# A change to a kernel

A Trainium2 kernel in Tile. Each change is traced through the code before it is run; then its result is given, and at the end why.

## The reference

~~~python
import numpy as np
import jax
import jax.numpy as jnp
def _softmax(x, axis=-1):
    return jax.nn.softmax(x, axis=axis)
def _gelu(x):
    return jax.nn.gelu(x, approximate=True)
def _silu(x):
    return jax.nn.silu(x)
def _sigmoid(x):
    return jax.nn.sigmoid(x)
def _layernorm(x, axis=-1, eps=1e-05):
    m = jnp.mean(x, axis=axis, keepdims=True)
    v = jnp.var(x, axis=axis, keepdims=True)
    return (x - m) / jnp.sqrt(v + eps)
def _scatter_add(tgt, idx, src, axis=0):
    return tgt.at[idx].add(src)
def _segment_sum(src, seg, n):
    return jax.ops.segment_sum(src, seg, n)
kernel_name = 'mk_prb_d1_jaxref_r4_9d34b8'
def setup_inputs(seed: int=0):
    np.random.seed(seed)
    _w = jnp.asarray
    def _L0_attn_setup():
        import jax, jax.numpy as jnp
        import numpy as np
        B, L, C, H, W = (4, 1024, 256, 16, 128)
        D = C // H
        STRIDE = W // 2
        def _local_attention(x, w_qkv, b_qkv, w_out, b_out):
            b, l, c = x.shape
            pad = -l % W
            x = jnp.pad(x, ((0, 0), (0, pad), (0, 0)))
            lp = l + pad
            qkv = (x @ w_qkv + b_qkv).reshape(b, lp, 3, H, D).transpose(2, 0, 3, 1, 4)
            q, k, v = (qkv[0], qkv[1], qkv[2])
            nw = (lp - W) // STRIDE + 1
            idx = jnp.arange(nw)[:, None] * STRIDE + jnp.arange(W)[None, :]
            qw = q[:, :, idx, :]
            kw = k[:, :, idx, :]
            vw = v[:, :, idx, :]
            scores = jnp.einsum('bhnqd,bhnkd->bhnqk', qw, kw) / jnp.sqrt(jnp.float32(D))
            probs = jax.nn.softmax(scores, axis=-1)
            ow = jnp.einsum('bhnqk,bhnkd->bhnqd', probs, vw)
            o = ow.transpose(0, 2, 3, 1, 4).reshape(b, nw * W, c)
            o = o @ w_out + b_out
            return o[:, :l, :]
        key = jax.random.key(seed)
        k0, k1, k2 = jax.random.split(key, 3)
        s = 0.02
        return {'x': jax.random.normal(k0, (B, L, C), jnp.float32), 'w_qkv': jax.random.normal(k1, (C, 3 * C), jnp.float32) * s, 'b_qkv': jnp.zeros((3 * C,), jnp.float32), 'w_out': jax.random.normal(k2, (C, C), jnp.float32) * s, 'b_out': jnp.zeros((C,), jnp.float32)}
    _L0_attn_in = _L0_attn_setup()
    def _L0_ffn_setup():
        import jax, jax.numpy as jnp
        import numpy as np
        TOP_K = 2
        key = jax.random.key(seed)
        k1, k2, k3, k4 = jax.random.split(key, 4)
        B, T, D, H, E = (2, 512, 256, 512, 8)
        x = jax.random.normal(k1, (B, T, D), dtype=jnp.float32)
        w12 = jax.random.normal(k2, (E, 2 * H, D), dtype=jnp.float32) * D ** (-0.5)
        w3 = jax.random.normal(k3, (E, D, H), dtype=jnp.float32) * H ** (-0.5)
        gate_w = jax.random.normal(k4, (E, D), dtype=jnp.float32) * D ** (-0.5)
        return {'x': x, 'w12': w12, 'w3': w3, 'gate_w': gate_w}
    _L0_ffn_in = _L0_ffn_setup()
    _d = {'L0_attn_x': _L0_attn_in['x'], 'L0_attn_w_qkv': _L0_attn_in['w_qkv'], 'L0_attn_b_qkv': _L0_attn_in['b_qkv'], 'L0_attn_w_out': _L0_attn_in['w_out'], 'L0_attn_b_out': _L0_attn_in['b_out'], 'L0_ffn_w12': _L0_ffn_in['w12'], 'L0_ffn_w3': _L0_ffn_in['w3'], 'L0_ffn_gate_w': _L0_ffn_in['gate_w']}
    _x0 = _d['L0_attn_x']
    _d['L0_attn_x'] = jax.random.normal(jax.random.fold_in(jax.random.key(seed), 1), (8, 512, 256), dtype=_x0.dtype)
    del _x0
    return _d
def reference(L0_attn_x, L0_attn_w_qkv, L0_attn_b_qkv, L0_attn_w_out, L0_attn_b_out, L0_ffn_w12, L0_ffn_w3, L0_ffn_gate_w):
    def _L0_attn_ref(x, w_qkv, b_qkv, w_out, b_out):
        import jax, jax.numpy as jnp
        import numpy as np
        B, L, C, H, W = (4, 1024, 256, 16, 128)
        D = C // H
        STRIDE = W // 2
        def _local_attention(x, w_qkv, b_qkv, w_out, b_out):
            b, l, c = x.shape
            pad = -l % W
            x = jnp.pad(x, ((0, 0), (0, pad), (0, 0)))
            lp = l + pad
            qkv = (x @ w_qkv + b_qkv).reshape(b, lp, 3, H, D).transpose(2, 0, 3, 1, 4)
            q, k, v = (qkv[0], qkv[1], qkv[2])
            nw = (lp - W) // STRIDE + 1
            idx = jnp.arange(nw)[:, None] * STRIDE + jnp.arange(W)[None, :]
            qw = q[:, :, idx, :]
            kw = k[:, :, idx, :]
            vw = v[:, :, idx, :]
            scores = jnp.einsum('bhnqd,bhnkd->bhnqk', qw, kw) / jnp.sqrt(jnp.float32(D))
            probs = jax.nn.softmax(scores, axis=-1)
            ow = jnp.einsum('bhnqk,bhnkd->bhnqd', probs, vw)
            o = ow.transpose(0, 2, 3, 1, 4).reshape(b, nw * W, c)
            o = o @ w_out + b_out
            return o[:, :l, :]
        return _local_attention(x, w_qkv, b_qkv, w_out, b_out)
    def _L0_ffn_ref(x, w12, w3, gate_w):
        import jax, jax.numpy as jnp
        import numpy as np
        TOP_K = 2
        E = gate_w.shape[0]
        H = w3.shape[-1]
        scores = jnp.einsum('btd,ed->bte', x, gate_w)
        topk_scores, topk_idx = jax.lax.top_k(scores, TOP_K)
        topk_probs = jax.nn.softmax(topk_scores, axis=-1)
        total_probs = jnp.sum(jax.nn.one_hot(topk_idx, E, dtype=topk_probs.dtype) * topk_probs[..., None], axis=-2)
        h12 = jnp.einsum('btd,ehd->bteh', x, w12)
        h1, h2 = (h12[..., :H], h12[..., H:])
        hidden = jax.nn.silu(h1) * h2
        expert_out = jnp.einsum('bteh,edh->bted', hidden, w3)
        y = jnp.sum(total_probs[..., None] * expert_out, axis=-2)
        return y
    x = L0_attn_x
    xn = _layernorm(x, axis=-1)
    x = x + _L0_attn_ref(xn, L0_attn_w_qkv, L0_attn_b_qkv, L0_attn_w_out, L0_attn_b_out) + _L0_ffn_ref(xn, L0_ffn_w12, L0_ffn_w3, L0_ffn_gate_w)
    return x
_drawn_inputs = setup_inputs
def setup_inputs(seed=0):
    import zlib
    import numpy as np
    out = dict(_drawn_inputs(seed))
    spreads = {'L0_attn_b_qkv': (0.0, 0.285), 'L0_attn_b_out': (0.0, 0.1)}
    factors = {'L0_attn_w_qkv': 7.014}
    for name, (base, spread) in spreads.items():
        noise = np.random.default_rng([zlib.crc32(name.encode()), seed]).standard_normal(out[name].shape)
        drawn = base * np.exp(spread * noise) if base else spread * noise
        out[name] = jnp.asarray(drawn.astype(out[name].dtype))
    for name, factor in factors.items():
        out[name] = (out[name] * factor).astype(out[name].dtype)
    return out
~~~

## The kernel

This version passes the check below.

~~~python
from contextlib import ExitStack
import concourse.bass as bass
import concourse.tile as tile
from concourse import mybir
from concourse.masks import make_identity
from concourse._compat import with_exitstack
F32 = mybir.dt.float32
AF = mybir.ActivationFunctionType
ALU = mybir.AluOpType
AX = mybir.AxisListType
PSUM = bass.MemoryType.PSUM
P = 128
B, L, C = 8, 512, 256
HEADS, D = 16, 16
W, STRIDE = 128, 64
NWIN = L // W
LQ = (NWIN - 1) * STRIDE + W
E, FF = 8, 512
KC = C // P
FC = FF // P
NT = L // P
HP = 32
NJ = P // HP
NG = HEADS // NJ
VW = 18
EPS = 1e-5
MASKED = -1e38
@with_exitstack
def tile_attn_moe_block(
    ctx: ExitStack,
    tc: tile.TileContext,
    x: bass.AP,
    w_qk: bass.AP,
    b_qk: bass.AP,
    w_v: bass.AP,
    b_v: bass.AP,
    w_out: bass.AP,
    b_out: bass.AP,
    w12t: bass.AP,
    w3t: bass.AP,
    gate_wt: bass.AP,
    out: bass.AP,
):
    nc = tc.nc
    const = ctx.enter_context(tc.tile_pool(name="const", bufs=1))
    res = ctx.enter_context(tc.tile_pool(name="res", bufs=1))
    wpool = ctx.enter_context(tc.tile_pool(name="w", bufs=2))
    lnp = ctx.enter_context(tc.tile_pool(name="ln", bufs=2))
    small = ctx.enter_context(tc.tile_pool(name="small", bufs=2))
    ffn = ctx.enter_context(tc.tile_pool(name="ffn", bufs=2))
    att = ctx.enter_context(tc.tile_pool(name="att", bufs=2))
    ps_h = ctx.enter_context(tc.tile_pool(name="ps_h", bufs=3, space=PSUM))
    ps_y = ctx.enter_context(tc.tile_pool(name="ps_y", bufs=2, space=PSUM))
    ps_s = ctx.enter_context(tc.tile_pool(name="ps_s", bufs=2, space=PSUM))
    ps_m = ctx.enter_context(tc.tile_pool(name="ps_m", bufs=1, space=PSUM))
    acc = [res.tile([P, NT, C], F32, tag=f"acc{b}", name=f"acc{b}") for b in range(B)]
    xnT = [res.tile([P, KC, L], F32, tag=f"xnT{b}", name=f"xnT{b}") for b in range(B)]
    prob = [res.tile([P, NT, E], F32, tag=f"prob{b}", name=f"prob{b}") for b in range(B)]
    def load_x(b):
        nc.sync.dma_start(out=acc[b], in_=x[b].rearrange("(t p) c -> p t c", p=P))
    def load_expert(e):
        w12 = wpool.tile([P, KC, 2 * FF], F32, tag="w12", name=f"w12_{e}")
        nc.sync.dma_start(out=w12, in_=w12t[e].rearrange("(k p) h -> p k h", p=P))
        w3 = wpool.tile([P, FC, C], F32, tag="w3", name=f"w3_{e}")
        nc.sync.dma_start(out=w3, in_=w3t[e].rearrange("(k p) c -> p k c", p=P))
        return w12, w3
    load_x(0)
    gw = const.tile([P, KC, E], F32, name="gw")
    nc.gpsimd.dma_start(out=gw, in_=gate_wt.rearrange("(k p) e -> p k e", p=P))
    experts = [load_expert(0)]
    load_x(1)
    wqk = const.tile([P, KC, 2, NG, P], F32, name="wqk")
    nc.gpsimd.dma_start(
        out=wqk, in_=w_qk.rearrange("(k p) s g m -> p k s g m", p=P)
    )
    wv = const.tile([P, KC, HEADS * VW], F32, name="wv")
    nc.gpsimd.dma_start(out=wv, in_=w_v.rearrange("(k p) m -> p k m", p=P))
    wo = const.tile([P, KC, C], F32, name="wo")
    nc.gpsimd.dma_start(out=wo, in_=w_out.rearrange("(k p) c -> p k c", p=P))
    bqk = const.tile([P, 2 * NG], F32, name="bqk")
    nc.gpsimd.dma_start(out=bqk, in_=b_qk)
    bv = const.tile([P, HEADS * VW], F32, name="bv")
    nc.gpsimd.dma_start(out=bv, in_=b_v.partition_broadcast(P))
    bo = const.tile([P, C], F32, name="bo")
    nc.gpsimd.dma_start(out=bo, in_=b_out.partition_broadcast(P))
    for b in range(2, B):
        load_x(b)
    ident = const.tile([P, P], F32, name="ident")
    make_identity(nc, ident)
    eps = const.tile([P, 1], F32, name="eps")
    nc.gpsimd.memset(eps, EPS)
    order = const.tile([P, E], F32, name="order")
    for e in range(E):
        nc.gpsimd.memset(order[:, e : e + 1], float(e - E))
    order_b = order.unsqueeze(1).to_broadcast([P, NT, E])
    mpads = []
    for i in range(2):
        mpad = const.tile([P, NG, P], F32, tag=f"mpad{i}", name=f"mpad{i}")
        nc.gpsimd.memset(mpad, 0.0)
        mpads.append(mpad)
    def over_e(t):
        return t.unsqueeze(2).to_broadcast([P, NT, E])
    def first_best(s, tag):
        m = small.tile([P, NT], F32, tag=f"m{tag}", name=f"m{tag}")
        nc.vector.tensor_reduce(m, s, AX.X, ALU.max)
        hit = small.tile([P, NT, E], F32, tag="hit", name="hit")
        nc.vector.tensor_tensor(hit, s, over_e(m), ALU.is_ge)
        nc.vector.tensor_tensor(hit, hit, order_b, ALU.mult)
        first = small.tile([P, NT], F32, tag="first", name="first")
        nc.vector.tensor_reduce(first, hit, AX.X, ALU.min)
        one = small.tile([P, NT, E], F32, tag=f"one{tag}", name=f"one{tag}")
        nc.vector.tensor_tensor(one, order_b, over_e(first), ALU.is_equal)
        return m, one
    def prologue(b):
        mv = small.tile([P, NT, 2], F32, tag="mv", name="mv")
        for t in range(NT):
            st = small.tile([P, 6], F32, tag="st", name="st")
            nc.vector.bn_stats(st, acc[b][:, t, :])
            nc.vector.bn_aggr(mv[:, t, :], st)
        rstd = small.tile([P, NT], F32, tag="rstd", name="rstd")
        nc.scalar.activation(rstd, mv[:, :, 1], AF.Sqrt, bias=eps)
        nc.vector.reciprocal(rstd, rstd)
        xn = lnp.tile([P, NT, C], F32, tag="xn", name="xn")
        for t in range(NT):
            nc.vector.tensor_scalar(
                xn[:, t, :],
                acc[b][:, t, :],
                mv[:, t, 0:1],
                rstd[:, t : t + 1],
                ALU.subtract,
                ALU.mult,
            )
        nc.gpsimd.tensor_tensor(
            acc[b], acc[b], bo.unsqueeze(1).to_broadcast([P, NT, C]), ALU.add
        )
        for k in range(KC):
            pt = ps_s.tile([P, L], F32, tag="s", name="pt")
            for t in range(NT):
                nc.tensor.transpose(
                    pt[:, t * P : (t + 1) * P], xn[:, t, k * P : (k + 1) * P], ident
                )
            nc.scalar.copy(xnT[b][:, k, :], pt)
        pg = ps_m.tile([P, 512], F32, tag="m", name="pg")
        for t in range(NT):
            for k in range(KC):
                nc.tensor.matmul(
                    pg[:, t * E : (t + 1) * E],
                    xnT[b][:, k, t * P : (t + 1) * P],
                    gw[:, k, :],
                    start=(k == 0),
                    stop=(k == KC - 1),
                )
        s = small.tile([P, NT, E], F32, tag="score", name="score")
        nc.vector.tensor_copy(s.rearrange("p t e -> p (t e)"), pg[:, : NT * E])
        m1, one1 = first_best(s, "a")
        rest = small.tile([P, NT, E], F32, tag="rest", name="rest")
        nc.vector.scalar_tensor_tensor(rest, one1, MASKED, s, ALU.mult, ALU.add)
        m2, one2 = first_best(rest, "b")
        p2 = small.tile([P, NT], F32, tag="p2", name="p2")
        nc.vector.tensor_tensor(p2, m2, m1, ALU.subtract)
        nc.scalar.activation(p2, p2, AF.Exp)
        p1 = small.tile([P, NT], F32, tag="p1", name="p1")
        nc.vector.tensor_scalar(p1, p2, 1.0, None, ALU.add)
        nc.vector.reciprocal(p1, p1)
        nc.vector.tensor_tensor(p2, p2, p1, ALU.mult)
        nc.vector.tensor_tensor(one1, one1, over_e(p1), ALU.mult)
        nc.vector.tensor_tensor(one2, one2, over_e(p2), ALU.mult)
        nc.vector.tensor_tensor(prob[b], one1, one2, ALU.add)
    def attention():
        for b in range(B):
            qT = att.tile([P, NG, LQ], F32, tag="qT", name=f"qT{b}")
            kT = att.tile([P, NG, LQ], F32, tag="kT", name=f"kT{b}")
            for g in range(NG):
                for side, dst in ((0, qT), (1, kT)):
                    pq = ps_m.tile([P, 512], F32, tag="m", name="pq")
                    for k in range(KC):
                        nc.tensor.matmul(
                            pq[:, :LQ],
                            wqk[:, k, side, g, :],
                            xnT[b][:, k, :LQ],
                            start=(k == 0),
                            stop=(k == KC - 1),
                        )
                    bias = bqk[:, side * NG + g : side * NG + g + 1]
                    if side == 0:
                        nc.vector.tensor_scalar(
                            dst[:, g, :], pq[:, :LQ], bias, D**-0.5, ALU.add, ALU.mult
                        )
                    else:
                        nc.scalar.activation(
                            dst[:, g, :], pq[:, :LQ], AF.Identity, bias=bias
                        )
                    yield
            for n in range(NWIN):
                yield from window(b, n, qT, kT)
    def window(b, n, qT, kT):
        w0 = n * STRIDE
        pv = ps_m.tile([P, 512], F32, tag="m", name="pval")
        for k in range(KC):
            nc.tensor.matmul(
                pv[:, : HEADS * VW],
                xnT[b][:, k, w0 : w0 + W],
                wv[:, k, :],
                start=(k == 0),
                stop=(k == KC - 1),
            )
        v = att.tile([P, HEADS, VW], F32, tag="v", name="v")
        nc.vector.tensor_tensor(
            v.rearrange("p h d -> p (h d)"), pv[:, : HEADS * VW], bv, ALU.add
        )
        yield
        mpad = mpads[n % 2]
        for j in range(NJ):
            rows = slice(j * HP, (j + 1) * HP)
            sc = ps_s.tile([P, NG, W], F32, tag="s", name="sc")
            for g in range(NG):
                nc.tensor.matmul(
                    sc[:, g, :],
                    qT[rows, g, w0 : w0 + W],
                    kT[rows, g, w0 : w0 + W],
                    start=True,
                    stop=True,
                )
            nc.vector.tensor_reduce(
                mpad[:, :, j * HP + D], sc, AX.X, ALU.max, negate=True
            )
            yield
        pm = ps_m.tile([P, 512], F32, tag="m", name="pm")
        for g in range(NG):
            nc.tensor.transpose(pm[:, g * P : (g + 1) * P], mpad[:, g, :], ident)
        qa = att.tile([P, NG, W], F32, tag="qa", name="qa")
        nc.vector.tensor_tensor(
            qa, pm.rearrange("p (g q) -> p g q", g=NG), qT[:, :, w0 : w0 + W], ALU.add
        )
        yield
        pr = att.tile([P, NJ, NG, W], F32, tag="pr", name="pr")
        for j in range(NJ):
            rows = slice(j * HP, (j + 1) * HP)
            st = ps_s.tile([P, NG, W], F32, tag="s", name="scT")
            for g in range(NG):
                nc.tensor.matmul(
                    st[:, g, :],
                    kT[rows, g, w0 : w0 + W],
                    qa[rows, g, :],
                    start=True,
                    stop=True,
                )
            nc.scalar.activation(pr[:, j, :, :], st, AF.Exp)
            yield
        po = ps_m.tile([P, 512], F32, tag="m", name="po")
        pw = po[:, : HEADS * VW].rearrange("p (h d) -> p h d", h=HEADS)
        for j in range(NJ):
            for g in range(NG):
                h = g * NJ + j
                nc.tensor.matmul(
                    pw[:, h, :], pr[:, j, g, :], v[:, h, :], start=True, stop=True
                )
        rden = att.tile([P, HEADS], F32, tag="rden", name="rden")
        nc.vector.reciprocal(rden, pw[:, :, D])
        o = att.tile([P, HEADS, D], F32, tag="o", name="o")
        nc.vector.tensor_tensor(
            o, pw[:, :, :D], rden.unsqueeze(2).to_broadcast([P, HEADS, D]), ALU.mult
        )
        yield
        pt = ps_m.tile([P, 512], F32, tag="m", name="pot")
        of = o.rearrange("p h d -> p (h d)")
        for k in range(KC):
            nc.tensor.transpose(
                pt[:, k * P : (k + 1) * P], of[:, k * P : (k + 1) * P], ident
            )
        oT = att.tile([P, KC, W], F32, tag="oT", name="oT")
        nc.scalar.copy(oT.rearrange("p k q -> p (k q)"), pt[:, : KC * W])
        yield
        pp = ps_m.tile([P, 512], F32, tag="m", name="pp")
        for k in range(KC):
            nc.tensor.matmul(
                pp[:, :C], oT[:, k, :], wo[:, k, :], start=(k == 0), stop=(k == KC - 1)
            )
        nc.vector.tensor_tensor(acc[b][:, n, :], pp[:, :C], acc[b][:, n, :], ALU.add)
        yield
    def hidden(w12, b, f, hid):
        ph = []
        for half in range(2):
            p = ps_h.tile([P, L], F32, tag="h", name=f"h{half + 1}")
            col = half * FF + f * P
            for k in range(KC):
                nc.tensor.matmul(
                    p,
                    w12[:, k, col : col + P],
                    xnT[b][:, k, :],
                    start=(k == 0),
                    stop=(k == KC - 1),
                )
            ph.append(p)
        s = ffn.tile([P, L], F32, tag="silu", name="silu", bufs=3)
        nc.scalar.activation(s, ph[0], AF.Silu)
        nc.vector.tensor_tensor(hid[:, f, :], ph[1], s, ALU.mult)
    def project(w3, e, b, t, hid):
        p = ps_y.tile([P, C], F32, tag="y", name="y")
        for f in range(FC):
            nc.tensor.matmul(
                p,
                hid[:, f, t * P : (t + 1) * P],
                w3[:, f, :],
                start=(f == 0),
                stop=(f == FC - 1),
            )
        nc.vector.scalar_tensor_tensor(
            acc[b][:, t, :],
            p,
            prob[b][:, t, e : e + 1],
            acc[b][:, t, :],
            ALU.mult,
            ALU.add,
        )
    def store(b):
        nc.sync.dma_start(out=out[b].rearrange("(t p) c -> p t c", p=P), in_=acc[b])
    prologue(0)
    prologue(1)
    stages = attention()
    units = [(e, b) for e in range(E) for b in range(B)]
    before = None
    for e, b in [*units, (None, None)]:
        if e is not None:
            if b == 0 and e + 1 < E:
                experts.append(load_expert(e + 1))
            hid = ffn.tile([P, FC, L], F32, tag="hid", name=f"hid_{e}_{b}")
            if e == 0 and b + 2 < B:
                prologue(b + 2)
        for i in range(FC):
            if e is not None:
                hidden(experts[e][0], b, i, hid)
                next(stages, None)
            if before is not None:
                pe, pb, phid = before
                project(experts[pe][1], pe, pb, i, phid)
                next(stages, None)
        if before is not None and before[0] == E - 1:
            store(before[1])
        before = (e, b, hid) if e is not None else None
    for _ in stages:
        raise AssertionError("attention must end among the experts")
def kernel(
    L0_attn_x,
    L0_attn_w_qkv,
    L0_attn_b_qkv,
    L0_attn_w_out,
    L0_attn_b_out,
    L0_ffn_w12,
    L0_ffn_w3,
    L0_ffn_gate_w,
):
    import numpy as np
    import concourse.bacc as bacc
    from concourse.bass_utils import run_bass_kernel_spmd
    w_qkv = np.asarray(L0_attn_w_qkv).reshape(C, 3, HEADS, D)
    b_qkv = np.asarray(L0_attn_b_qkv).reshape(3, HEADS, D)
    f32 = np.float32
    w_qk = np.zeros((C, 2, HEADS, HP), f32)
    w_qk[..., :D] = w_qkv[:, :2]
    b_qk = np.zeros((2, HEADS, HP), f32)
    b_qk[..., :D] = b_qkv[:2]
    b_qk[1, :, D] = 1.0
    w_v = np.zeros((C, HEADS, VW), f32)
    w_v[..., :D] = w_qkv[:, 2]
    b_v = np.zeros((HEADS, VW), f32)
    b_v[..., :D] = b_qkv[2]
    b_v[:, D] = 1.0
    ins = {
        "x": np.asarray(L0_attn_x),
        "w_qk": w_qk.reshape(C, 2, NG, P),
        "b_qk": b_qk.reshape(2 * NG, P).T,
        "w_v": w_v.reshape(C, HEADS * VW),
        "b_v": b_v.reshape(HEADS * VW),
        "w_out": np.asarray(L0_attn_w_out),
        "b_out": np.asarray(L0_attn_b_out),
        "w12t": np.asarray(L0_ffn_w12).transpose(0, 2, 1),
        "w3t": np.asarray(L0_ffn_w3).transpose(0, 2, 1),
        "gate_wt": np.asarray(L0_ffn_gate_w).T,
    }
    nc = bacc.Bacc("TRN2", target_bir_lowering=False, num_devices=1)
    arrays, args = {}, []
    for name, a in ins.items():
        a = np.ascontiguousarray(a)
        arrays[f"in_{name}"] = a
        args.append(
            nc.dram_tensor(
                f"in_{name}", a.shape, mybir.dt.from_np(a.dtype), kind="ExternalInput"
            ).ap()
        )
    args.append(nc.dram_tensor("out_0", (B, L, C), F32, kind="ExternalOutput").ap())
    with tile.TileContext(nc) as tc:
        tile_attn_moe_block(tc, *args)
    r = run_bass_kernel_spmd(nc, [arrays], core_ids=[0])
    return r.results[0]["out_0"]
~~~

## The check

Each version is built for the chip and then run in the instruction-level simulator with its race detector on. The run must end, and the outputs must be finite and agree with the reference within bounds. A version can fail by a data race, a semaphore race, a deadlock, NaN or inf, wrong values, a read of memory that it has not written, or a refusal by the build. The simulator fills memory that was never written with NaN and refuses most reads of bytes that still belong to an earlier tile. Tile gives a tile its slot at its first write; tiles of one tag take their slots in the order in which the code first writes them, while other ready work may be reordered; a deadlock over slots is found when the kernel is built. The race detector takes semaphore waits and drains, with what follows from them, as order. Queue order serves between TensorE's matmuls and transposes, except in the row-tile case below; on another engine it does not order a compute instruction's write after an earlier compute instruction's read, whatever the distance. It also counts as data races, when nothing orders them, two engines on one PSUM bank and 32-partition quadrant, reads included; two matmuls from different row tiles of one tiling mode into one bank and quadrant; and two Pool instructions in which different Q7 cores both read or both write the same 16 partitions, the cores being counted from each operand's start partition. A wait on an engine's compute instruction covers its earlier compute instructions. Most reads of SBUF or PSUM bytes last written under another tensor's name are refused, padding included.

## Change 1, to the kernel above

~~~diff
--- before.py
+++ after.py
@@ -5,10 +5,13 @@
 from concourse.masks import make_identity
 from concourse._compat import with_exitstack
 F32 = mybir.dt.float32
+I32 = mybir.dt.int32
 AF = mybir.ActivationFunctionType
 ALU = mybir.AluOpType
 AX = mybir.AxisListType
 PSUM = bass.MemoryType.PSUM
+DRAM = bass.MemoryType.DRAM
+PE = mybir.EngineType.PE
 P = 128
 B, L, C = 8, 512, 256
 HEADS, D = 16, 16
@@ -25,6 +28,12 @@
 VW = 18
 EPS = 1e-5
 MASKED = -1e38
+TT = B * NT
+SLOTS = 2 * TT + E - 1
+W3AT = KC * 2 * FF
+EW = W3AT + FC * C
+FIRST = 6
+SCAN = 16
 @with_exitstack
 def tile_attn_moe_block(
     ctx: ExitStack,
@@ -44,31 +53,35 @@
     nc = tc.nc
     const = ctx.enter_context(tc.tile_pool(name="const", bufs=1))
     res = ctx.enter_context(tc.tile_pool(name="res", bufs=1))
-    wpool = ctx.enter_context(tc.tile_pool(name="w", bufs=2))
-    lnp = ctx.enter_context(tc.tile_pool(name="ln", bufs=2))
     small = ctx.enter_context(tc.tile_pool(name="small", bufs=2))
-    ffn = ctx.enter_context(tc.tile_pool(name="ffn", bufs=2))
-    att = ctx.enter_context(tc.tile_pool(name="att", bufs=2))
-    ps_h = ctx.enter_context(tc.tile_pool(name="ps_h", bufs=3, space=PSUM))
+    k4 = ctx.enter_context(tc.tile_pool(name="k4", bufs=2))
+    k5 = ctx.enter_context(tc.tile_pool(name="k5", bufs=4))
+    k2 = ctx.enter_context(tc.tile_pool(name="k2", bufs=9))
+    k1 = ctx.enter_context(tc.tile_pool(name="k1", bufs=12))
+    ps_h = ctx.enter_context(tc.tile_pool(name="ps_h", bufs=4, space=PSUM))
+    ps_m = ctx.enter_context(tc.tile_pool(name="ps_m", bufs=2, space=PSUM))
     ps_y = ctx.enter_context(tc.tile_pool(name="ps_y", bufs=2, space=PSUM))
-    ps_s = ctx.enter_context(tc.tile_pool(name="ps_s", bufs=2, space=PSUM))
-    ps_m = ctx.enter_context(tc.tile_pool(name="ps_m", bufs=1, space=PSUM))
-    acc = [res.tile([P, NT, C], F32, tag=f"acc{b}", name=f"acc{b}") for b in range(B)]
-    xnT = [res.tile([P, KC, L], F32, tag=f"xnT{b}", name=f"xnT{b}") for b in range(B)]
-    prob = [res.tile([P, NT, E], F32, tag=f"prob{b}", name=f"prob{b}") for b in range(B)]
-    def load_x(b):
-        nc.sync.dma_start(out=acc[b], in_=x[b].rearrange("(t p) c -> p t c", p=P))
-    def load_expert(e):
-        w12 = wpool.tile([P, KC, 2 * FF], F32, tag="w12", name=f"w12_{e}")
-        nc.sync.dma_start(out=w12, in_=w12t[e].rearrange("(k p) h -> p k h", p=P))
-        w3 = wpool.tile([P, FC, C], F32, tag="w3", name=f"w3_{e}")
-        nc.sync.dma_start(out=w3, in_=w3t[e].rearrange("(k p) c -> p k c", p=P))
-        return w12, w3
-    load_x(0)
+    dram = ctx.enter_context(tc.tile_pool(name="dram", bufs=1, space=DRAM))
+    xg = dram.tile([SLOTS * P, C], F32, name="xg")
+    yg = dram.tile([SLOTS * P, C], F32, name="yg")
+    rd = [dram.tile([NT, P, C], F32, tag=f"rd{b}", name=f"rd{b}") for b in range(B)]
+    wall = res.tile([P, E * EW], F32, name="wall")
+    x_all = wall[:, : TT * C].rearrange("p (t c) -> p t c", c=C)
+    xn_all = wall[:, 5 * EW : 5 * EW + TT * C].rearrange("p (t c) -> p t c", c=C)
+    xnT = [res.tile([P, KC, LQ], F32, tag=f"xnT{b}", name=f"xnT{b}") for b in range(B)]
+    for b in range(B):
+        nc.sync.dma_start(
+            out=x_all[:, b * NT : (b + 1) * NT, :],
+            in_=x[b].rearrange("(t p) c -> p t c", p=P),
+        )
+    zero = const.tile([P, C], F32, name="zero")
+    nc.gpsimd.memset(zero, 0.0)
+    nc.sync.dma_start(
+        out=xg.rearrange("(i p) c -> p i c", p=P),
+        in_=zero.unsqueeze(1).to_broadcast([P, SLOTS, C]),
+    )
     gw = const.tile([P, KC, E], F32, name="gw")
     nc.gpsimd.dma_start(out=gw, in_=gate_wt.rearrange("(k p) e -> p k e", p=P))
-    experts = [load_expert(0)]
-    load_x(1)
     wqk = const.tile([P, KC, 2, NG, P], F32, name="wqk")
     nc.gpsimd.dma_start(
         out=wqk, in_=w_qk.rearrange("(k p) s g m -> p k s g m", p=P)
@@ -83,8 +96,6 @@
     nc.gpsimd.dma_start(out=bv, in_=b_v.partition_broadcast(P))
     bo = const.tile([P, C], F32, name="bo")
     nc.gpsimd.dma_start(out=bo, in_=b_out.partition_broadcast(P))
-    for b in range(2, B):
-        load_x(b)
     ident = const.tile([P, P], F32, name="ident")
     make_identity(nc, ident)
     eps = const.tile([P, 1], F32, name="eps")
@@ -92,108 +103,233 @@
     order = const.tile([P, E], F32, name="order")
     for e in range(E):
         nc.gpsimd.memset(order[:, e : e + 1], float(e - E))
-    order_b = order.unsqueeze(1).to_broadcast([P, NT, E])
+    order_b = order.unsqueeze(1).to_broadcast([P, TT, E])
     mpads = []
     for i in range(2):
         mpad = const.tile([P, NG, P], F32, tag=f"mpad{i}", name=f"mpad{i}")
         nc.gpsimd.memset(mpad, 0.0)
         mpads.append(mpad)
-    def over_e(t):
-        return t.unsqueeze(2).to_broadcast([P, NT, E])
-    def first_best(s, tag):
-        m = small.tile([P, NT], F32, tag=f"m{tag}", name=f"m{tag}")
-        nc.vector.tensor_reduce(m, s, AX.X, ALU.max)
-        hit = small.tile([P, NT, E], F32, tag="hit", name="hit")
-        nc.vector.tensor_tensor(hit, s, over_e(m), ALU.is_ge)
-        nc.vector.tensor_tensor(hit, hit, order_b, ALU.mult)
-        first = small.tile([P, NT], F32, tag="first", name="first")
-        nc.vector.tensor_reduce(first, hit, AX.X, ALU.min)
-        one = small.tile([P, NT, E], F32, tag=f"one{tag}", name=f"one{tag}")
-        nc.vector.tensor_tensor(one, order_b, over_e(first), ALU.is_equal)
-        return m, one
+    ones = const.tile([P, P], F32, name="ones")
+    nc.gpsimd.memset(ones, 1.0)
+    earlier = const.tile([P, P], F32, name="earlier")
+    nc.gpsimd.affine_select(
+        out=earlier,
+        in_=ones,
+        compare_op=ALU.is_gt,
+        fill=0.0,
+        base=0,
+        pattern=[[1, P]],
+        channel_multiplier=-1,
+    )
+    counti = const.tile([P, SLOTS], I32, name="counti")
+    nc.gpsimd.iota(counti, pattern=[[1, SLOTS]], base=0, channel_multiplier=0)
+    count = const.tile([P, SLOTS], F32, name="count")
+    nc.gpsimd.tensor_copy(count, counti)
+    scores = ps_y.tile([P, TT, E], F32, tag="y", name="scores")
     def prologue(b):
+        xt = x_all[:, b * NT : (b + 1) * NT, :]
+        xn = xn_all[:, b * NT : (b + 1) * NT, :]
         mv = small.tile([P, NT, 2], F32, tag="mv", name="mv")
         for t in range(NT):
             st = small.tile([P, 6], F32, tag="st", name="st")
-            nc.vector.bn_stats(st, acc[b][:, t, :])
+            nc.vector.bn_stats(st, xt[:, t, :])
             nc.vector.bn_aggr(mv[:, t, :], st)
         rstd = small.tile([P, NT], F32, tag="rstd", name="rstd")
         nc.scalar.activation(rstd, mv[:, :, 1], AF.Sqrt, bias=eps)
         nc.vector.reciprocal(rstd, rstd)
-        xn = lnp.tile([P, NT, C], F32, tag="xn", name="xn")
         for t in range(NT):
             nc.vector.tensor_scalar(
                 xn[:, t, :],
-                acc[b][:, t, :],
+                xt[:, t, :],
                 mv[:, t, 0:1],
                 rstd[:, t : t + 1],
                 ALU.subtract,
                 ALU.mult,
             )
-        nc.gpsimd.tensor_tensor(
-            acc[b], acc[b], bo.unsqueeze(1).to_broadcast([P, NT, C]), ALU.add
-        )
+        rest = k4.tile([P, KC, L], F32, tag="k4", name="xnTall")
         for k in range(KC):
-            pt = ps_s.tile([P, L], F32, tag="s", name="pt")
+            pt = ps_h.tile([P, L], F32, tag="h", name="pt")
             for t in range(NT):
                 nc.tensor.transpose(
                     pt[:, t * P : (t + 1) * P], xn[:, t, k * P : (k + 1) * P], ident
                 )
-            nc.scalar.copy(xnT[b][:, k, :], pt)
-        pg = ps_m.tile([P, 512], F32, tag="m", name="pg")
+            nc.scalar.copy(rest[:, k, :], pt)
+        nc.gpsimd.tensor_copy(xnT[b], rest[:, :, :LQ])
         for t in range(NT):
             for k in range(KC):
                 nc.tensor.matmul(
-                    pg[:, t * E : (t + 1) * E],
-                    xnT[b][:, k, t * P : (t + 1) * P],
+                    scores[:, b * NT + t, :],
+                    rest[:, k, t * P : (t + 1) * P],
                     gw[:, k, :],
                     start=(k == 0),
                     stop=(k == KC - 1),
                 )
-        s = small.tile([P, NT, E], F32, tag="score", name="score")
-        nc.vector.tensor_copy(s.rearrange("p t e -> p (t e)"), pg[:, : NT * E])
-        m1, one1 = first_best(s, "a")
-        rest = small.tile([P, NT, E], F32, tag="rest", name="rest")
+    def over_e(t):
+        return t.unsqueeze(2).to_broadcast([P, TT, E])
+    desk = [
+        wall[:, TT * C + i * TT * E : TT * C + (i + 1) * TT * E].rearrange(
+            "p (t e) -> p t e", e=E
+        )
+        for i in range(6)
+    ]
+    idx = [const.tile([P, TT], I32, tag=f"idx{i}", name=f"idx{i}") for i in range(2)]
+    p1 = const.tile([P, TT], F32, name="p1")
+    p2 = const.tile([P, TT], F32, name="p2")
+    expert = const.tile([P, SLOTS], I32, name="expert")
+    def route():
+        s, hit, one1, rest, one2, both = desk
+        m1 = small.tile([P, TT], F32, tag="m1", name="m1")
+        m2 = small.tile([P, TT], F32, tag="m2", name="m2")
+        first = small.tile([P, TT], F32, tag="first", name="first")
+        def first_best(sc, m, one):
+            nc.vector.tensor_reduce(m, sc, AX.X, ALU.max)
+            nc.vector.tensor_tensor(hit, sc, over_e(m), ALU.is_ge)
+            nc.vector.tensor_tensor(hit, hit, order_b, ALU.mult)
+            nc.vector.tensor_reduce(first, hit, AX.X, ALU.min)
+            nc.vector.tensor_tensor(one, order_b, over_e(first), ALU.is_equal)
+        nc.vector.tensor_copy(s, scores)
+        first_best(s, m1, one1)
         nc.vector.scalar_tensor_tensor(rest, one1, MASKED, s, ALU.mult, ALU.add)
-        m2, one2 = first_best(rest, "b")
-        p2 = small.tile([P, NT], F32, tag="p2", name="p2")
+        first_best(rest, m2, one2)
+        nc.vector.tensor_tensor(both, one1, one2, ALU.add)
+        scan = []
+        for i in range(2):
+            t = const.tile([P, SCAN + TT, E], F32, tag=f"scan{i}", name=f"scan{i}")
+            nc.gpsimd.memset(t[:, :SCAN, :], 0.0)
+            scan.append(t)
+        nc.vector.tensor_copy(scan[0][:, SCAN:, :], both)
+        step, a = 1, 0
+        while step < TT:
+            nc.vector.tensor_tensor(
+                scan[1 - a][:, SCAN:, :],
+                scan[a][:, SCAN:, :],
+                scan[a][:, SCAN - step : SCAN + TT - step, :],
+                ALU.add,
+            )
+            step, a = 2 * step, 1 - a
+        pr = ps_m.tile([P, TT + 1, E], F32, tag="m", name="rank")
+        nc.tensor.matmul(
+            pr.rearrange("p t e -> p (t e)"),
+            ones,
+            scan[a][:, SCAN - 1 :, :].rearrange("p t e -> p (t e)"),
+            start=True,
+            stop=False,
+            skip_group_check=True,
+        )
+        nc.tensor.matmul(
+            pr[:, :TT, :].rearrange("p t e -> p (t e)"),
+            earlier,
+            both.rearrange("p t e -> p (t e)"),
+            start=False,
+            stop=True,
+            skip_group_check=True,
+        )
         nc.vector.tensor_tensor(p2, m2, m1, ALU.subtract)
         nc.scalar.activation(p2, p2, AF.Exp)
-        p1 = small.tile([P, NT], F32, tag="p1", name="p1")
         nc.vector.tensor_scalar(p1, p2, 1.0, None, ALU.add)
         nc.vector.reciprocal(p1, p1)
         nc.vector.tensor_tensor(p2, p2, p1, ALU.mult)
-        nc.vector.tensor_tensor(one1, one1, over_e(p1), ALU.mult)
-        nc.vector.tensor_tensor(one2, one2, over_e(p2), ALU.mult)
-        nc.vector.tensor_tensor(prob[b], one1, one2, ALU.add)
-    def attention():
-        for b in range(B):
-            qT = att.tile([P, NG, LQ], F32, tag="qT", name=f"qT{b}")
-            kT = att.tile([P, NG, LQ], F32, tag="kT", name=f"kT{b}")
-            for g in range(NG):
-                for side, dst in ((0, qT), (1, kT)):
-                    pq = ps_m.tile([P, 512], F32, tag="m", name="pq")
-                    for k in range(KC):
-                        nc.tensor.matmul(
-                            pq[:, :LQ],
-                            wqk[:, k, side, g, :],
-                            xnT[b][:, k, :LQ],
-                            start=(k == 0),
-                            stop=(k == KC - 1),
-                        )
-                    bias = bqk[:, side * NG + g : side * NG + g + 1]
-                    if side == 0:
-                        nc.vector.tensor_scalar(
-                            dst[:, g, :], pq[:, :LQ], bias, D**-0.5, ALU.add, ALU.mult
-                        )
-                    else:
-                        nc.scalar.activation(
-                            dst[:, g, :], pq[:, :LQ], AF.Identity, bias=bias
-                        )
-                    yield
-            for n in range(NWIN):
-                yield from window(b, n, qT, kT)
-    def window(b, n, qT, kT):
+        full = small.tile([P, E, TT], F32, tag="full", name="full", bufs=1)
+        nc.vector.scalar_tensor_tensor(
+            full,
+            count[:, :TT].unsqueeze(1).to_broadcast([P, E, TT]),
+            float(P),
+            pr[:, TT, :].unsqueeze(2).to_broadcast([P, E, TT]),
+            ALU.mult,
+            ALU.is_lt,
+        )
+        tiles = [
+            const.tile([P, E + E], F32, tag=f"tiles{i}", name=f"tiles{i}")
+            for i in range(2)
+        ]
+        for t in tiles:
+            nc.gpsimd.memset(t[:, :E], 0.0)
+        nc.vector.tensor_reduce(tiles[0][:, E:], full, AX.X, ALU.add)
+        step, i = 1, 0
+        while step < E:
+            nc.vector.tensor_tensor(
+                tiles[1 - i][:, E:],
+                tiles[i][:, E:],
+                tiles[i][:, E - step : 2 * E - step],
+                ALU.add,
+            )
+            step, i = 2 * step, 1 - i
+        base = tiles[i][:, E - 1 : 2 * E - 1]
+        slot = hit
+        nc.vector.scalar_tensor_tensor(
+            slot,
+            base.unsqueeze(1).to_broadcast([P, TT, E]),
+            float(P),
+            pr[:, :TT, :],
+            ALU.mult,
+            ALU.add,
+        )
+        for one, ix in ((one1, idx[0]), (one2, idx[1])):
+            nc.vector.tensor_tensor(one, one, slot, ALU.mult)
+            nc.vector.tensor_reduce(first, one, AX.X, ALU.add)
+            nc.vector.tensor_copy(ix, first)
+        ge = small.tile([P, SLOTS, E - 1], F32, tag="ge", name="ge", bufs=1)
+        nc.vector.tensor_tensor(
+            ge,
+            count.unsqueeze(2).to_broadcast([P, SLOTS, E - 1]),
+            base[:, 1:].unsqueeze(1).to_broadcast([P, SLOTS, E - 1]),
+            ALU.is_ge,
+        )
+        ef = small.tile([P, SLOTS], F32, tag="ef", name="ef", bufs=1)
+        nc.vector.tensor_reduce(ef, ge, AX.X, ALU.add)
+        nc.vector.tensor_scalar(expert, ef, float(EW), None, ALU.mult)
+    def dispatch():
+        for t in range(TT):
+            for ix in idx:
+                nc.gpsimd.indirect_dma_start(
+                    out=xg,
+                    out_offset=bass.IndirectOffsetOnAxis(ap=ix[:, t : t + 1], axis=0),
+                    in_=xn_all[:, t, :],
+                    in_offset=None,
+                )
+    def load_experts():
+        for e in range(E):
+            at = e * EW
+            nc.sync.dma_start(
+                out=wall[:, at : at + W3AT].rearrange("p (k h) -> p k h", k=KC),
+                in_=w12t[e].rearrange("(k p) h -> p k h", p=P),
+            )
+            nc.sync.dma_start(
+                out=wall[:, at + W3AT : at + EW].rearrange("p (k c) -> p k c", k=FC),
+                in_=w3t[e].rearrange("(k p) c -> p k c", p=P),
+            )
+    def attention(b):
+        xb = k4.tile([P, NT, C], F32, tag="k4", name=f"xb{b}")
+        nc.sync.dma_start(out=xb, in_=x[b].rearrange("(t p) c -> p t c", p=P))
+        nc.gpsimd.tensor_tensor(
+            xb, xb, bo.unsqueeze(1).to_broadcast([P, NT, C]), ALU.add
+        )
+        qT = k5.tile([P, NG, LQ], F32, tag="k5", name=f"qT{b}")
+        kT = k5.tile([P, NG, LQ], F32, tag="k5", name=f"kT{b}")
+        for g in range(NG):
+            for side, dst in ((0, qT), (1, kT)):
+                pq = ps_m.tile([P, 512], F32, tag="m", name="pq")
+                for k in range(KC):
+                    nc.tensor.matmul(
+                        pq[:, :LQ],
+                        wqk[:, k, side, g, :],
+                        xnT[b][:, k, :],
+                        start=(k == 0),
+                        stop=(k == KC - 1),
+                    )
+                bias = bqk[:, side * NG + g : side * NG + g + 1]
+                if side == 0:
+                    nc.vector.tensor_scalar(
+                        dst[:, g, :], pq[:, :LQ], bias, D**-0.5, ALU.add, ALU.mult
+                    )
+                else:
+                    nc.scalar.activation(
+                        dst[:, g, :], pq[:, :LQ], AF.Identity, bias=bias
+                    )
+                yield
+        for n in range(NWIN):
+            yield from window(b, n, qT, kT, xb)
+    def window(b, n, qT, kT, xb):
         w0 = n * STRIDE
         pv = ps_m.tile([P, 512], F32, tag="m", name="pval")
         for k in range(KC):
@@ -204,15 +340,15 @@
                 start=(k == 0),
                 stop=(k == KC - 1),
             )
-        v = att.tile([P, HEADS, VW], F32, tag="v", name="v")
+        v = k1.tile([P, HEADS, VW], F32, tag="k1", name="v")
         nc.vector.tensor_tensor(
             v.rearrange("p h d -> p (h d)"), pv[:, : HEADS * VW], bv, ALU.add
         )
         yield
-        mpad = mpads[n % 2]
+        mpad = mpads[b % 2]
         for j in range(NJ):
             rows = slice(j * HP, (j + 1) * HP)
-            sc = ps_s.tile([P, NG, W], F32, tag="s", name="sc")
+            sc = ps_h.tile([P, NG, W], F32, tag="h", name="sc")
             for g in range(NG):
                 nc.tensor.matmul(
                     sc[:, g, :],
@@ -228,15 +364,15 @@
         pm = ps_m.tile([P, 512], F32, tag="m", name="pm")
         for g in range(NG):
             nc.tensor.transpose(pm[:, g * P : (g + 1) * P], mpad[:, g, :], ident)
-        qa = att.tile([P, NG, W], F32, tag="qa", name="qa")
+        qa = k2.tile([P, NG, W], F32, tag="k2", name="qa")
         nc.vector.tensor_tensor(
             qa, pm.rearrange("p (g q) -> p g q", g=NG), qT[:, :, w0 : w0 + W], ALU.add
         )
         yield
-        pr = att.tile([P, NJ, NG, W], F32, tag="pr", name="pr")
+        prs = []
         for j in range(NJ):
             rows = slice(j * HP, (j + 1) * HP)
-            st = ps_s.tile([P, NG, W], F32, tag="s", name="scT")
+            st = ps_h.tile([P, NG, W], F32, tag="h", name="scT")
             for g in range(NG):
                 nc.tensor.matmul(
                     st[:, g, :],
@@ -245,101 +381,164 @@
                     start=True,
                     stop=True,
                 )
-            nc.scalar.activation(pr[:, j, :, :], st, AF.Exp)
+            pr = k2.tile([P, NG, W], F32, tag="k2", name="pr")
+            nc.scalar.activation(pr, st, AF.Exp)
+            prs.append(pr)
             yield
-        po = ps_m.tile([P, 512], F32, tag="m", name="po")
+        po = ps_y.tile([P, 512], F32, tag="y", name="po")
         pw = po[:, : HEADS * VW].rearrange("p (h d) -> p h d", h=HEADS)
         for j in range(NJ):
             for g in range(NG):
                 h = g * NJ + j
                 nc.tensor.matmul(
-                    pw[:, h, :], pr[:, j, g, :], v[:, h, :], start=True, stop=True
-                )
-        rden = att.tile([P, HEADS], F32, tag="rden", name="rden")
+                    pw[:, h, :], prs[j][:, g, :], v[:, h, :], start=True, stop=True
+                )
+        rden = small.tile([P, HEADS], F32, tag="rden", name="rden")
         nc.vector.reciprocal(rden, pw[:, :, D])
-        o = att.tile([P, HEADS, D], F32, tag="o", name="o")
+        o = k1.tile([P, HEADS, D], F32, tag="k1", name="o")
         nc.vector.tensor_tensor(
             o, pw[:, :, :D], rden.unsqueeze(2).to_broadcast([P, HEADS, D]), ALU.mult
         )
         yield
-        pt = ps_m.tile([P, 512], F32, tag="m", name="pot")
+        pt = ps_y.tile([P, 512], F32, tag="y", name="pot")
         of = o.rearrange("p h d -> p (h d)")
         for k in range(KC):
             nc.tensor.transpose(
                 pt[:, k * P : (k + 1) * P], of[:, k * P : (k + 1) * P], ident
             )
-        oT = att.tile([P, KC, W], F32, tag="oT", name="oT")
+        oT = k1.tile([P, KC, W], F32, tag="k1", name="oT")
         nc.scalar.copy(oT.rearrange("p k q -> p (k q)"), pt[:, : KC * W])
         yield
-        pp = ps_m.tile([P, 512], F32, tag="m", name="pp")
+        pp = ps_y.tile([P, 512], F32, tag="y", name="pp")
         for k in range(KC):
             nc.tensor.matmul(
                 pp[:, :C], oT[:, k, :], wo[:, k, :], start=(k == 0), stop=(k == KC - 1)
             )
-        nc.vector.tensor_tensor(acc[b][:, n, :], pp[:, :C], acc[b][:, n, :], ALU.add)
+        r = k1.tile([P, C], F32, tag="k1", name="r")
+        nc.vector.tensor_tensor(r, pp[:, :C], xb[:, n, :], ALU.add)
+        nc.sync.dma_start(out=rd[b][n], in_=r)
         yield
-    def hidden(w12, b, f, hid):
+    def fetch(i):
+        g = k1.tile([P, C], F32, tag="k1", name="xgt")
+        nc.sync.dma_start(out=g, in_=xg[i * P : (i + 1) * P, :])
+        return g
+    def turn(g):
+        pt = ps_m.tile([P, 512], F32, tag="m", name="pxg")
+        for k in range(KC):
+            nc.tensor.transpose(
+                pt[:, k * P : (k + 1) * P], g[:, k * P : (k + 1) * P], ident
+            )
+        gT = k1.tile([P, KC, P], F32, tag="k1", name="xgT")
+        nc.scalar.copy(gT.rearrange("p k t -> p (k t)"), pt[:, : KC * P])
+        return gT
+    def hidden(gT, at):
         ph = []
         for half in range(2):
-            p = ps_h.tile([P, L], F32, tag="h", name=f"h{half + 1}")
-            col = half * FF + f * P
+            p = ps_h.tile([P, FF], F32, tag="h", name=f"h{half + 1}")
             for k in range(KC):
                 nc.tensor.matmul(
                     p,
-                    w12[:, k, col : col + P],
-                    xnT[b][:, k, :],
+                    gT[:, k, :],
+                    wall[:, bass.ds(at + (k * 2 * FF + half * FF), FF)],
                     start=(k == 0),
                     stop=(k == KC - 1),
                 )
             ph.append(p)
-        s = ffn.tile([P, L], F32, tag="silu", name="silu", bufs=3)
+        s = k2.tile([P, FF], F32, tag="k2", name="silu")
         nc.scalar.activation(s, ph[0], AF.Silu)
-        nc.vector.tensor_tensor(hid[:, f, :], ph[1], s, ALU.mult)
-    def project(w3, e, b, t, hid):
-        p = ps_y.tile([P, C], F32, tag="y", name="y")
+        hid = k2.tile([P, FF], F32, tag="k2", name="hid")
+        nc.vector.tensor_tensor(hid, ph[1], s, ALU.mult)
+        return hid
+    def turn_hidden(hid):
+        pt = ps_m.tile([P, 512], F32, tag="m", name="phid")
+        for f in range(FC):
+            nc.tensor.transpose(
+                pt[:, f * P : (f + 1) * P], hid[:, f * P : (f + 1) * P], ident
+            )
+        hT = k2.tile([P, FC, P], F32, tag="k2", name="hidT")
+        nc.scalar.copy(hT.rearrange("p f t -> p (f t)"), pt)
+        return hT
+    def project(i, hT, at):
+        py = ps_y.tile([P, 512], F32, tag="y", name="py")
         for f in range(FC):
             nc.tensor.matmul(
-                p,
-                hid[:, f, t * P : (t + 1) * P],
-                w3[:, f, :],
+                py[:, :C],
+                hT[:, f, :],
+                wall[:, bass.ds(at + (W3AT + f * C), C)],
                 start=(f == 0),
                 stop=(f == FC - 1),
             )
-        nc.vector.scalar_tensor_tensor(
-            acc[b][:, t, :],
-            p,
-            prob[b][:, t, e : e + 1],
-            acc[b][:, t, :],
-            ALU.mult,
-            ALU.add,
-        )
-    def store(b):
-        nc.sync.dma_start(out=out[b].rearrange("(t p) c -> p t c", p=P), in_=acc[b])
-    prologue(0)
-    prologue(1)
-    stages = attention()
-    units = [(e, b) for e in range(E) for b in range(B)]
-    before = None
-    for e, b in [*units, (None, None)]:
-        if e is not None:
-            if b == 0 and e + 1 < E:
-                experts.append(load_expert(e + 1))
-            hid = ffn.tile([P, FC, L], F32, tag="hid", name=f"hid_{e}_{b}")
-            if e == 0 and b + 2 < B:
-                prologue(b + 2)
-        for i in range(FC):
-            if e is not None:
-                hidden(experts[e][0], b, i, hid)
-                next(stages, None)
+        y = k1.tile([P, C], F32, tag="k1", name="y")
+        nc.vector.tensor_copy(y, py[:, :C])
+        nc.sync.dma_start(out=yg[i * P : (i + 1) * P, :], in_=y)
+    def where(i):
+        return nc.values_load(
+            expert[0:1, i : i + 1],
+            engines=(PE,),
+            min_val=0,
+            max_val=(E - 1) * EW,
+            skip_runtime_bounds_check_because="a count of at most E - 1 times EW",
+        )
+    def experts():
+        got = [fetch(0), fetch(1)]
+        turned = turn(got[0])
+        at = where(0)
+        before = None
+        for i in range(SLOTS):
+            if i + 2 < SLOTS:
+                got.append(fetch(i + 2))
+            hid = hidden(turned, at)
+            if i + 1 < SLOTS:
+                turned = turn(got[i + 1])
+                after = where(i + 1)
             if before is not None:
-                pe, pb, phid = before
-                project(experts[pe][1], pe, pb, i, phid)
-                next(stages, None)
-        if before is not None and before[0] == E - 1:
-            store(before[1])
-        before = (e, b, hid) if e is not None else None
-    for _ in stages:
-        raise AssertionError("attention must end among the experts")
+                project(*before)
+            before = (i, turn_hidden(hid), at)
+            at = after
+        project(*before)
+    def combine(b, t):
+        T = b * NT + t
+        r = k1.tile([P, C], F32, tag="k1", name="rc")
+        nc.sync.dma_start(out=r, in_=rd[b][t])
+        for ix, p in zip(idx, (p1, p2)):
+            g = k1.tile([P, C], F32, tag="k1", name="yt")
+            nc.gpsimd.indirect_dma_start(
+                out=g,
+                out_offset=None,
+                in_=yg,
+                in_offset=bass.IndirectOffsetOnAxis(ap=ix[:, T : T + 1], axis=0),
+            )
+            nc.vector.scalar_tensor_tensor(
+                r, g, p[:, T : T + 1], r, ALU.mult, ALU.add
+            )
+        nc.sync.dma_start(out=out[b, t * P : (t + 1) * P, :], in_=r)
+    def together(gens):
+        gens = list(gens)
+        live = []
+        while gens or live:
+            while gens and len(live) < 2:
+                live.append(gens.pop(0))
+            for g in list(live):
+                if next(g, live) is live:
+                    live.remove(g)
+            yield
+    for b in range(B):
+        prologue(b)
+    route()
+    dispatch()
+    load_experts()
+    for _ in together(attention(b) for b in range(FIRST)):
+        pass
+    experts()
+    done = [(b, t) for b in range(FIRST) for t in range(NT)]
+    for n, _ in enumerate(together(attention(b) for b in range(FIRST, B))):
+        if n % 2 and done:
+            combine(*done.pop(0))
+    for b, t in done:
+        combine(b, t)
+    for b in range(FIRST, B):
+        for t in range(NT):
+            combine(b, t)
 def kernel(
     L0_attn_x,
     L0_attn_w_qkv,
~~~

### Trace

**Step 1. Hunks in order.**
- Constants: I32, DRAM, PE. TT = 32, SLOTS = 71, W3AT = 2048, EW = 3072, FIRST = 6, SCAN = 16.
- Pools: k4×2, k5×4, k2×9, k1×12 in SBUF; ps_h 4, ps_m 2, ps_y 2; DRAM tiles `xg`, `yg`, `rd`.
- `wall` holds x, xn and the routing desk, later the expert weights. `xnT` shrinks to LQ = 320. `xg` is zeroed.
- New constants `ones`, `earlier`, `count`; `scores` is a PSUM tile, tag "y".
- `prologue` writes views of `wall`, `xnT` and `scores`. `route`, `dispatch` and `load_experts` are new.
- `together` runs two `attention(b)` generators in lockstep; their result goes to `rd`.
- Experts run on gathered 128-row slots with a weight offset in a PE register; `combine` gathers from `yg`.

**Step 2. Space.** PSUM is 4 + 2 + 2 = 8 banks, and each tile is at most 2 KiB. SBUF per partition, padded to 32 bytes:
- wall 98304; xnT 8 × 2560 = 20480.
- const: zero 1024, gw 64, wqk 8192, wv 2304, wo 2048, bqk 32, bv 1152, bo 1024, ident 512, eps 32, order 32, mpads 4096, ones and earlier 1024, counti and count 576, idx 256, p1 and p2 256, expert 288, scan 3072, tiles 128. Sum 26112.
- small: 2 × 544 + full 1024 + ge 2016 + ef 288 = 4416.
- k4 8192, k5 20480, k2 18432, k1 12 × 1152 = 13824.

The total is 210240. The Trainium skill's SBUF page gives 224 KiB less 16 KiB of descriptor scratch, about 212992. It fits with about 2,600 bytes to spare, a narrow margin.

**Step 3. Aliases inside `wall`.** x occupies columns 0..8191, the desk 8192..9727, xn 15360..23551; `wall` ends at 24576. Does anything overlap while live? No. Expert 2 (6144..9215) overwrites x and desk, and expert 5 starts at 15360 over xn. `load_experts()` is written after `route()` and `dispatch()`, so those writes follow the last reads as tracked dependencies. All views carry one tensor name, so no foreign bytes are read.

**Step 4. Routing arithmetic.** The scan takes steps 1, 2, 4, 8, 16, five flips, ending with `a` = 1. The lowest read starts at SCAN - 16 = 0, zeroed in both buffers. `scan[a][:, SCAN - 1 :, :]` is 33 entries: exclusive sums for t = 0..31, then the total. The `ones` matmul sums partitions into 264 columns; `earlier[p, i]` is 1 for i > p and adds earlier tokens of the same tile. The second matmul has `start=False` over a subset of columns whose bits the first set, so it accumulates. Ranks are exact integers.

`full` compares 128·j with the total n for j = 0..31, giving ceil(n/128); n is at most 4096, so 32 suffices. The prefix over experts takes 1, 2, 4 and ends in `tiles[1]`, whose first eight columns are zeroed. `base` is the exclusive prefix. The sum of ceilings is at most 64 + 7 = 71 = SLOTS, so every row index is below 9088. `hit` becomes `slot` only after both `first_best` calls have read it. `slot` reads one PSUM tensor, as does `full`.

**Step 5. Unwritten DRAM.** Could a slot row be unwritten? All 71 × 128 rows of `xg` are zeroed first, and the 64 scatters name the whole of `xg` as output, so each is a write after the earlier ones and `fetch` a read after them. Indices within one scatter are distinct, because ranks are unique. `yg` gets all 71 blocks from `project`, and both gathers read it after that. `rd[b][n]` is written for n = 0..3 before its `combine`. Nothing is left uninitialised.

**Step 6. Register offsets.** `expert` holds e·3072, with e = the count of bases reached, 0..7. The largest access starts at 21504 + 2048 + 768 and runs 256, ending at 24576, exactly the tile's end. For k = 1, half = 1 the w12 read starts at 1536 and ends at 2048. `experts()` keeps `at` for slot i in `before`, so `project` gets its own slot's offset while `hidden` uses the next one. At i = 70 nothing new is loaded and `project(*before)` finishes it. How Tile bounds a register-held slice for dependencies is not printed; the only writers after x and xn are the weight loads, and the range 0..21504 is declared.

**Step 7. Expert algebra.** `gT` is channel × token, stationary, and w12 is channel × 512, moving, so `ph` is token × FF in one bank. `hidT` has f on partitions, w3 rows match, and the result is token × C. Each transpose fills disjoint columns without accumulation. `combine` multiplies by p1 for `idx[0]` and p2 for `idx[1]`, and adds to x + b_out + attention from `rd`. This equals the reference sum.

**Step 8. k2 slots under lockstep.** Two windows want 5 + 5 tiles out of 9. Is that a cycle? Order: qaA, qaB, pA0, pB0, pA1, pB1, pA2, pB2, pA3, then pB3 as the tenth. It needs qaA, last read by A's j = 3 score matmuls, which precede pA3's Exp and need nothing of pB3. The next window's qaA takes qaB's slot, and its qaB takes pA0's, read in A's `po`. Every release precedes the request.

**Step 9. k1 in the last phase.** Window v lives from its round to `po`, ten rounds later, while combines on odd rounds add three tiles each: about fifteen. Could the twelfth wait on v for ever? `po` needs v and prs, and prs use k2 only; combines touch no PSUM. So `po` can run while combine tiles wait, and rc and yt free themselves. No cycle arises. k4 holds two xb per pair, k5 four, matching the pair count; every pair has equal length, 8 + 4 × 13 = 60 rounds, so pairs start and end together.

**Step 10. mpad and banks.** `mpads[b % 2]` serves pairs (0,1), (2,3), (4,5), (6,7), always distinct; zero columns stay zero, and each window rewrites all sixteen used columns before its transposes. Row tiles j each write their own "h" tile, and the bank is handed on after the DVE or ACT read. `scores` keeps one bank through the prologues; its groups finish k = 0, 1 before the next start flag, so clearing the bits is harmless. The one reader, `tensor_copy(s, scores)`, follows all 64 matmuls.

**Step 11. Operand legality.** GpSimd operands are SBUF: `tensor_copy(xnT[b], rest[:, :, :LQ])`, iota, memset, affine_select. All start at partition 0, so no different cores meet. Casting to I32 is done by DVE on exact integers, not by DMA. The zero-fill repeats its source, not its destination, with 8 × 71 descriptors an engine, far below 65,535.

**Step 12. Weighing.** No fault was found. The riskiest access is the register-offset read of `wall`, closed by `max_val=(E - 1) * EW` and by `load_experts()` standing before `experts()`. Residual risks are the margin of about 2,600 bytes and builder handling of 71 loaded values. The forecast is a pass.

Verdict before the run: it passes the check (chance of passing: 77 in 100).

### Result

The version passed the check.

## Why change 1 passed

A near version produced NaN or inf:

~~~text
NonfiniteError: xg_87 has 24064 nan elements, 73.4375%
~~~

From that version to this one:

~~~diff
--- before.py
+++ after.py
@@ -75,4 +75,10 @@
             in_=x[b].rearrange("(t p) c -> p t c", p=P),
         )
+    zero = const.tile([P, C], F32, name="zero")
+    nc.gpsimd.memset(zero, 0.0)
+    nc.sync.dma_start(
+        out=xg.rearrange("(i p) c -> p i c", p=P),
+        in_=zero.unsqueeze(1).to_broadcast([P, SLOTS, C]),
+    )
     gw = const.tile([P, KC, E], F32, name="gw")
     nc.gpsimd.dma_start(out=gw, in_=gate_wt.rearrange("(k p) e -> p k e", p=P))
~~~

The easiest place to break is the padding of the expert slots. There are 71 × 128 = 9088 rows in `xg`, while 4096 tokens with two experts each scatter only 8192. The indices are unique, so 896 rows receive no token, yet `fetch` reads every slot whole: `in_=xg[i * P : (i + 1) * P, :]`.

The zero fill, `in_=zero.unsqueeze(1).to_broadcast([P, SLOTS, C])`, writes all of them before `dispatch()`.

The near version lacks `zero`, its memset and that DMA. Its message counts 24064 NaN, 73.4375% of 32768 elements: one 128 × 256 slot, with 24064 / 256 = 94 rows unwritten and 34 filled. That this is the partly filled last slot of an expert is likely; the message does not say which slot.

The deciding rule is the check's: memory never written holds NaN, and the message shows it. What a chip would hold in those rows was not run. `combine` gathers only token rows, and the matmuls treat each row apart; whether NaN in one row would reach other rows in the PE transposes in `turn` was not run.

The other conditions also hold: ranks are unique, the slot sum is at most 71, and `load_experts()` follows the reads of x, the desk and xn in `wall`.

The trace in hindsight. The forecast was right. Step 5 decided it: "All 71 × 128 rows of `xg` are zeroed first" is exactly what the near version lacks. Recounting gives 210240 bytes with about 2,600 spare, 71 slots, 24576 as the end of the weight columns, 60 yields in each generator of a pair: none of these numbers is false. One clause of step 6 is too strong: "the only writers after x and xn are the weight loads" leaves out `route()`, which writes the desk in `wall` between them. Nothing rested on it, since step 3 had placed the desk and its last reads before `load_experts()`. Step 12 ranked the register-offset read above the padding rows, though step 5 had already closed the latter. Step 6 left open how a register-held slice of `wall` is tracked, on lines not printed. The pass settles that doubt, the space margin and the 71 loaded values for the build and the simulator only.

To carry over. When a change gathers rows into fixed-size slots and reads each slot whole, count the rows the scatter writes against the rows read, and find the line that fills the padding before the first read.
